# A change to a kernel

A Trainium2 kernel in Tile. Each change is traced through the code before it is run; then its result is given, and at the end why.

## The inputs

From the reference program:

~~~python
kernel_name = 'mk_recurrent_d1_jaxref_r8_0770d9'
_drawn_inputs = setup_inputs
def setup_inputs(seed: int=0):
    np.random.seed(seed)
    _w = jnp.asarray
    def _L0_attn_setup():
        import jax, jax.numpy as jnp
        import numpy as np
        K_FACTOR = 0.5
        key = jax.random.key(seed)
        k1, k2, k3, k4 = jax.random.split(key, 4)
        B, S, H, I = (1, 256, 512, 1376)
        x = jax.random.normal(k1, (B, S, H), dtype=jnp.float32)
        w_gate = jax.random.normal(k2, (I, H), dtype=jnp.float32) * 0.02
        w_up = jax.random.normal(k3, (I, H), dtype=jnp.float32) * 0.02
        w_down = jax.random.normal(k4, (H, I), dtype=jnp.float32) * 0.02
        return {'x': x, 'w_gate': w_gate, 'w_up': w_up, 'w_down': w_down}
    _L0_attn_in = _L0_attn_setup()
    def _L0_ffn_setup():
        import jax, jax.numpy as jnp
        import numpy as np
        DIM = 512
        INTER = 128
        E = 16
        GROUPS = 4
        LIM = 2
        K = 2
        SHARED_INTER = 2 * INTER
        SCALE = 1.0
        key = jax.random.key(seed)
        ks = jax.random.split(key, 16)
        def n(k, shape, s=0.02):
            return jax.random.normal(k, shape, jnp.float32) * s
        return {'x': jax.random.normal(ks[0], (1, 256, DIM), jnp.float32), 'router_w': n(ks[1], (DIM, E)), 'router_b': n(ks[2], (E,)), 'router_bias': n(ks[3], (E,), 1.0), 'ew1': n(ks[4], (E, DIM, INTER)), 'eb1': n(ks[5], (E, INTER)), 'ew2': n(ks[6], (E, DIM, INTER)), 'eb2': n(ks[7], (E, INTER)), 'ew3': n(ks[8], (E, INTER, DIM)), 'eb3': n(ks[9], (E, DIM)), 'sw1': n(ks[10], (DIM, SHARED_INTER)), 'sb1': n(ks[11], (SHARED_INTER,)), 'sw2': n(ks[12], (DIM, SHARED_INTER)), 'sb2': n(ks[13], (SHARED_INTER,)), 'sw3': n(ks[14], (SHARED_INTER, DIM)), 'sb3': n(ks[15], (DIM,))}
    _L0_ffn_in = _L0_ffn_setup()
    _d = {'L0_attn_x': _L0_attn_in['x'], 'L0_attn_w_gate': _L0_attn_in['w_gate'], 'L0_attn_w_up': _L0_attn_in['w_up'], 'L0_attn_w_down': _L0_attn_in['w_down'], 'L0_ffn_router_w': _L0_ffn_in['router_w'], 'L0_ffn_router_b': _L0_ffn_in['router_b'], 'L0_ffn_router_bias': _L0_ffn_in['router_bias'], 'L0_ffn_ew1': _L0_ffn_in['ew1'], 'L0_ffn_eb1': _L0_ffn_in['eb1'], 'L0_ffn_ew2': _L0_ffn_in['ew2'], 'L0_ffn_eb2': _L0_ffn_in['eb2'], 'L0_ffn_ew3': _L0_ffn_in['ew3'], 'L0_ffn_eb3': _L0_ffn_in['eb3'], 'L0_ffn_sw1': _L0_ffn_in['sw1'], 'L0_ffn_sb1': _L0_ffn_in['sb1'], 'L0_ffn_sw2': _L0_ffn_in['sw2'], 'L0_ffn_sb2': _L0_ffn_in['sb2'], 'L0_ffn_sw3': _L0_ffn_in['sw3'], 'L0_ffn_sb3': _L0_ffn_in['sb3']}
    _x0 = _d['L0_attn_x']
    _d['L0_attn_x'] = jax.random.normal(jax.random.fold_in(jax.random.key(seed), 1), (4, 256, 512), dtype=_x0.dtype)
    del _x0
    return _d
def setup_inputs(seed=0):
    import zlib
    import numpy as np
    out = dict(_drawn_inputs(seed))
    spreads = {}
    factors = {}
    for name, (base, spread) in spreads.items():
        noise = np.random.default_rng([zlib.crc32(name.encode()), seed]).standard_normal(out[name].shape)
        drawn = base * np.exp(spread * noise) if base else spread * noise
        out[name] = jnp.asarray(drawn.astype(out[name].dtype))
    for name, factor in factors.items():
        out[name] = (out[name] * factor).astype(out[name].dtype)
    return out
~~~

## The kernel

This version passes the check below.

~~~python
from contextlib import ExitStack
import concourse.bass as bass
import concourse.tile as tile
from concourse import mybir
from concourse.bass import ts
from concourse.masks import make_identity
from concourse._compat import with_exitstack
F32 = mybir.dt.float32
F16 = mybir.dt.float16
BF16 = mybir.dt.bfloat16
I32 = mybir.dt.int32
AF = mybir.ActivationFunctionType
ALU = mybir.AluOpType
AX = mybir.AxisListType
PSUM = bass.MemoryType.PSUM
DRAM = bass.MemoryType.DRAM
P = 128
H = 512
HC = H // P
I = 1376
IC = (I + P - 1) // P
K_DROP = I // 2
N_TOK = 1024
HALF = 512
TPH = HALF // P
E = 16
NG = 4
EPG = E // NG
NCH = E + 2
EPS = 1e-5
NEG = -3.0e38
COLS = [(0, 512), (512, 512), (1024, I - 1024)]
@with_exitstack
def swiglu_topk_gated_by_moe_kernel(
    ctx: ExitStack,
    tc: tile.TileContext,
    x: bass.AP,
    wg: bass.AP,
    wu: bass.AP,
    wd: bass.AP,
    wexp: bass.AP,
    bcols: bass.AP,
    b3: bass.AP,
    rw: bass.AP,
    rb: bass.AP,
    rbias: bass.AP,
    out: bass.AP,
):
    nc = tc.nc
    const = ctx.enter_context(tc.tile_pool(name="const", bufs=1))
    big = ctx.enter_context(tc.tile_pool(name="big", bufs=1))
    rows = ctx.enter_context(tc.tile_pool(name="rows", bufs=1))
    work = ctx.enter_context(tc.tile_pool(name="work", bufs=2))
    small = ctx.enter_context(tc.tile_pool(name="small", bufs=2))
    route = ctx.enter_context(tc.tile_pool(name="route", bufs=1))
    dram = ctx.enter_context(tc.tile_pool(name="dram", bufs=2, space=DRAM))
    ps = ctx.enter_context(tc.tile_pool(name="ps", bufs=4, space=PSUM))
    ps_y = ctx.enter_context(tc.tile_pool(name="ps_y", bufs=4, space=PSUM))
    def psum(name):
        return ps.tile([P, 512], F32, tag="mm", name=name)
    NT = N_TOK // P
    x_sb = big.tile([P, NT, H], F32, tag="x", name="x_sb")
    for t in range(NT):
        nc.sync.dma_start(x_sb[:, t, :], x[ts(t, P), :])
    wg_sb = big.tile([P, HC, I], F32, tag="wg", name="wg_sb")
    for c in range(HC):
        nc.sync.dma_start(wg_sb[:, c, :], wg[ts(c, P), :])
    rw_sb = const.tile([P, HC, E], F32, tag="rw", name="rw_sb")
    nc.gpsimd.dma_start(rw_sb, rw)
    rb_sb = const.tile([P, E], F32, tag="rb", name="rb_sb")
    nc.gpsimd.dma_start(rb_sb, rb.partition_broadcast(P))
    rbias_sb = const.tile([P, E], F32, tag="rbias", name="rbias_sb")
    nc.gpsimd.dma_start(rbias_sb, rbias.partition_broadcast(P))
    bcols_sb = const.tile([P, 2 * NCH], F32, tag="bcols", name="bcols_sb")
    nc.gpsimd.dma_start(bcols_sb, bcols)
    b3_sb = const.tile([E + 1, H], F32, tag="b3", name="b3_sb")
    nc.gpsimd.dma_start(b3_sb, b3)
    wu_sb = big.tile([P, HC, I], F32, tag="wu", name="wu_sb")
    wd_sb = big.tile([P, IC, H], F32, tag="wd", name="wd_sb")
    def load_down_weights():
        for c in range(HC):
            nc.gpsimd.dma_start(wu_sb[:, c, :], wu[ts(c, P), :])
        full = I // P
        nc.gpsimd.dma_start(
            wd_sb[:, :full, :], wd[: full * P, :].rearrange("(c p) h -> p c h", p=P)
        )
        nc.gpsimd.dma_start(wd_sb[: I - full * P, full, :], wd[full * P :, :])
    ident = const.tile([P, P], F32, tag="ident", name="ident")
    make_identity(nc, ident)
    eps_sb = const.tile([P, 1], F32, tag="eps", name="eps_sb")
    nc.vector.memset(eps_sb, EPS)
    order = const.tile([P, E], F32, tag="order", name="order")
    nc.gpsimd.iota(
        order, [[-1, E]], base=E, channel_multiplier=0, allow_small_or_imprecise_dtypes=True
    )
    ones = const.tile([P, I], BF16, tag="ones", name="ones")
    nc.gpsimd.memset(ones, 1.0)
    xnT = big.tile([P, HC, N_TOK], F32, tag="xnT", name="xnT")
    mv = const.tile([P, NT, 2], F32, tag="mv", name="mv")
    rstd = const.tile([P, NT], F32, tag="rstd", name="rstd")
    def layernorm(half):
        t0 = half * TPH
        for t in range(t0, t0 + TPH):
            st = small.tile([P, 6], F32, tag="st", name=f"st{t}")
            nc.vector.bn_stats(st, x_sb[:, t, :])
            nc.vector.bn_aggr(mv[:, t, :], st)
        r = rstd[:, t0 : t0 + TPH]
        var = mv[:, t0 : t0 + TPH, 1]
        ve = small.tile([P, TPH], F32, tag="ve", name=f"ve{half}")
        nc.vector.tensor_single_scalar(ve, var, EPS, ALU.add)
        sd = small.tile([P, TPH], F32, tag="sd", name=f"sd{half}")
        nc.scalar.activation(sd, var, AF.Sqrt, bias=eps_sb)
        r0 = small.tile([P, TPH], F32, tag="r0", name=f"r0_{half}")
        nc.vector.reciprocal(r0, sd)
        q = small.tile([P, TPH], F32, tag="q", name=f"q{half}")
        nc.vector.tensor_mul(q, r0, r0)
        nc.vector.tensor_mul(q, q, ve)
        nc.vector.tensor_scalar(q, q, -0.5, 1.5, ALU.mult, ALU.add)
        nc.vector.tensor_mul(r, r0, q)
        for t in range(t0, t0 + TPH):
            xn = work.tile([P, H], F32, tag="h", name=f"xn{t}", bufs=3)
            nc.vector.tensor_scalar(
                xn, x_sb[:, t, :], mv[:, t, 0:1], rstd[:, t : t + 1], ALU.subtract, ALU.mult
            )
            pt = psum(f"pt{t}")
            for c in range(HC):
                nc.tensor.transpose(pt[:, ts(c, P)], xn[:, ts(c, P)], ident)
            nc.scalar.copy(xnT[:, :, ts(t, P)], pt.rearrange("p (c n) -> p c n", c=HC))
    def bc(ap, n):
        return ap.unsqueeze(2).to_broadcast([P, TPH, n])
    def top2(v, n, tag):
        w = order[:, E - n :].unsqueeze(1).to_broadcast([P, TPH, n])
        marks = []
        for step in range(2):
            m = route.tile([P, TPH], F32, tag="tm", name=f"tm{tag}{step}")
            nc.vector.tensor_reduce(m, v, AX.X, ALU.max)
            pr = route.tile([P, TPH, n], F32, tag=f"pr{n}", name=f"pr{tag}{step}")
            nc.vector.tensor_tensor(pr, v, bc(m, n), ALU.is_equal)
            nc.vector.tensor_tensor(pr, pr, w, ALU.mult)
            f = route.tile([P, TPH], F32, tag="tf", name=f"tf{tag}{step}")
            nc.vector.tensor_reduce(f, pr, AX.X, ALU.max)
            oh = route.tile([P, TPH, n], F32, tag=f"oh{n}_{step}", name=f"oh{tag}{step}")
            nc.vector.tensor_tensor(oh, pr, bc(f, n), ALU.is_equal)
            marks.append(oh)
            if step == 0:
                v2 = route.tile([P, TPH, n], F32, tag=f"v2{n}", name=f"v2{tag}")
                nc.vector.scalar_tensor_tensor(v2, oh, NEG, v, ALU.mult, ALU.add)
                v = v2
        both = route.tile([P, TPH, n], F32, tag=f"both{n}", name=f"both{tag}")
        nc.vector.tensor_add(both, marks[0], marks[1])
        return both
    def router(half):
        t0 = half * TPH
        pl = psum(f"pl{half}")
        lv = pl[:, : TPH * E].rearrange("p (t e) -> p t e", t=TPH)
        for j in range(TPH):
            for c in range(HC):
                nc.tensor.matmul(
                    lv[:, j, :],
                    xnT[:, c, ts(t0 + j, P)],
                    rw_sb[:, c, :],
                    start=(c == 0),
                    stop=(c == HC - 1),
                )
        lg = route.tile([P, TPH, E], F32, tag="lg", name=f"lg{half}")
        nc.vector.tensor_tensor(
            lg, lv, rb_sb.unsqueeze(1).to_broadcast([P, TPH, E]), ALU.add
        )
        mx = route.tile([P, TPH], F32, tag="mx", name=f"mx{half}")
        nc.vector.tensor_reduce(mx, lg, AX.X, ALU.max)
        nc.vector.tensor_tensor(lg, lg, bc(mx, E), ALU.subtract)
        sc = route.tile([P, TPH, E], F32, tag="sc", name=f"sc{half}")
        nc.scalar.activation(sc, lg, AF.Exp)
        sm = route.tile([P, TPH], F32, tag="sm", name=f"sm{half}")
        nc.vector.tensor_reduce(sm, sc, AX.X, ALU.add)
        nc.vector.reciprocal(sm, sm)
        nc.vector.tensor_tensor(sc, sc, bc(sm, E), ALU.mult)
        nc.vector.tensor_tensor(
            sc, sc, rbias_sb.unsqueeze(1).to_broadcast([P, TPH, E]), ALU.add
        )
        gm = route.tile([P, TPH, NG], F32, tag="gm", name=f"gm{half}")
        nc.vector.tensor_reduce(
            gm, sc.rearrange("p t (g e) -> p t g e", g=NG), AX.X, ALU.max
        )
        keep = top2(gm, NG, f"g{half}")
        nc.vector.tensor_scalar(keep, keep, -1.0, -NEG, ALU.add, ALU.mult)
        mk = route.tile([P, TPH, E], F32, tag="mk", name=f"mk{half}")
        nc.vector.tensor_tensor(
            mk.rearrange("p t (g e) -> p (t g) e", g=NG),
            sc.rearrange("p t (g e) -> p (t g) e", g=NG),
            keep.rearrange("p t g -> p (t g)").unsqueeze(2).to_broadcast([P, TPH * NG, EPG]),
            ALU.add,
        )
        gate = top2(mk, E, f"e{half}")
        nc.vector.tensor_mul(gate, gate, sc)
        pg = psum(f"pg{half}")
        for j in range(TPH):
            nc.tensor.transpose(pg[:E, ts(j, P)], gate[:, j, :], ident)
        gT = small.tile([E + 1, HALF], F32, tag="gT", name=f"gT{half}")
        nc.vector.memset(gT, 1.0)
        nc.vector.tensor_copy(gT[:E, :], pg[:E, :])
        gd = dram.tile([E, HALF], F32, tag="gd", name=f"gd{half}")
        nc.sync.dma_start(gd, gT[:E, :])
        return gT, gd
    def gate_proj(t):
        s = rows.tile([P, I], F32, tag="s", name=f"s{t}", bufs=5)
        a = rows.tile([P, I], F32, tag="a", name=f"a{t}", bufs=4)
        for lo, n in COLS:
            pz = psum(f"pz{t}_{lo}")
            for c in range(HC):
                nc.tensor.matmul(
                    pz[:, :n],
                    xnT[:, c, ts(t, P)],
                    wg_sb[:, c, lo : lo + n],
                    start=(c == 0),
                    stop=(c == HC - 1),
                )
            nc.scalar.activation(s[:, lo : lo + n], pz[:, :n], AF.Silu)
        nc.vector.tensor_single_scalar(
            a.bitcast(I32), s.bitcast(I32), 0x7FFFFFFF, ALU.bitwise_and
        )
        return s, a
    class Search:
        def __init__(self, tiles, on_act, name):
            self.tiles, self.on_act, self.name = tiles, on_act, name
            self.cand = small.tile([P, len(tiles)], I32, tag=f"cand{on_act}", name=f"cand{name}")
            nc.vector.memset(self.cand.bitcast(F32), 2.0)
            self.bit = 30
        def count(self, i, cnt, c):
            junk = work.tile([P, I], BF16, tag="junk_d", name=f"jd{self.name}_{i}", bufs=1)
            nc.vector.tensor_scalar(
                junk, self.tiles[i], c, None, ALU.is_lt, ALU.add, accum_out=cnt
            )
        def step(self):
            b = self.bit
            if b < 0:
                return
            self.bit -= 1
            n = len(self.tiles)
            cnt = small.tile([P, n], F32, tag=f"cnt{self.on_act}", name=f"cnt{self.name}_{b}")
            cf = self.cand.bitcast(F32)
            for i in range(n):
                if self.on_act:
                    junk = work.tile([P, I], BF16, tag="junk_a", name=f"ja{self.name}_{b}_{i}", bufs=1)
                    nc.scalar.activation(
                        junk,
                        self.tiles[i],
                        AF.Sign,
                        bias=cf[:, i : i + 1],
                        scale=-1.0,
                        accum_out=cnt[:, i : i + 1],
                    )
                else:
                    self.count(i, cnt[:, i : i + 1], cf[:, i : i + 1])
            most = float(2 * (K_DROP - 1) - I if self.on_act else K_DROP - 1)
            flip = small.tile([P, n], I32, tag=f"flip{self.on_act}", name=f"flip{self.name}_{b}")
            nc.vector.tensor_scalar(flip, cnt, most, float(2**b), ALU.is_gt, ALU.mult)
            if b:
                nc.vector.scalar_tensor_tensor(
                    self.cand, flip, 1 << (b - 1), self.cand, ALU.bitwise_or, ALU.bitwise_xor
                )
            else:
                nc.vector.tensor_tensor(self.cand, self.cand, flip, ALU.bitwise_xor)
        def finish(self):
            while self.bit >= 0:
                self.step()
            n = len(self.tiles)
            if self.on_act:
                one = small.tile([P, n], I32, tag="one", name=f"one{self.name}")
                nc.vector.memset(one, 1)
                nxt = small.tile([P, n], I32, tag="nxt", name=f"nxt{self.name}")
                nc.vector.tensor_tensor(nxt, self.cand, one, ALU.add)
                cnt = small.tile([P, n], F32, tag="cntx", name=f"cntx{self.name}")
                for i in range(n):
                    self.count(i, cnt[:, i : i + 1], nxt.bitcast(F32)[:, i : i + 1])
                up = small.tile([P, n], I32, tag="up", name=f"up{self.name}")
                nc.vector.tensor_single_scalar(up, cnt, float(K_DROP - 1), ALU.is_le)
                nc.vector.tensor_tensor(self.cand, self.cand, up, ALU.add)
            return self.cand.bitcast(F32)
    def drop_smallest(t, s, a, thr):
        junk = work.tile([P, I], BF16, tag="junk_d", name=f"jl{t}", bufs=1)
        below = small.tile([P, 1], F32, tag="below", name=f"below{t}")
        nc.vector.tensor_scalar(junk, a, thr, None, ALU.is_lt, ALU.add, accum_out=below)
        nc.vector.tensor_single_scalar(below, below, float(-K_DROP), ALU.add)
        eq = work.tile([P, I], F16, tag="eq", name=f"eq{t}", bufs=1)
        nc.vector.tensor_scalar(eq, a, thr, None, ALU.is_equal)
        run = work.tile([P, I], F16, tag="run", name=f"run{t}", bufs=1)
        nc.vector.tensor_tensor_scan(run, ones, eq, below, ALU.mult, ALU.add)
        nc.vector.scalar_tensor_tensor(eq, run, 0.0, eq, ALU.is_gt, ALU.mult)
        nc.vector.scalar_tensor_tensor(run, a, thr, eq, ALU.is_gt, ALU.max)
        nc.gpsimd.tensor_tensor(s, s, run, ALU.mult)
    def load_expert(half, e):
        w = work.tile([P, 3 * H], F32, tag="wexp", name=f"wexp{half}_{e}")
        nc.sync.dma_start(w, wexp[e])
        return w
    def moe(half, gT, gd, each):
        cols = slice(half * HALF, (half + 1) * HALF)
        y = []
        for j in range(TPH):
            py = ps_y.tile([P, H], F32, tag="y", name=f"py{half}_{j}")
            nc.tensor.matmul(py, gT[:, ts(j, P)], b3_sb, start=True, stop=False)
            y.append(py)
        def up(e):
            w = load_expert(half, e)
            gb = None
            if e < E:
                gb = work.tile([P, HALF], F32, tag="gb", name=f"gb{half}_{e}", bufs=3)
                nc.sync.dma_start(gb, gd[e].partition_broadcast(P))
            pa, pb = psum(f"pa{half}_{e}"), psum(f"pb{half}_{e}")
            for k, pk in enumerate((pa, pb)):
                for c in range(HC):
                    nc.tensor.matmul(
                        pk,
                        w[:, k * H + c * P : k * H + (c + 1) * P],
                        xnT[:, c, cols],
                        start=(c == 0),
                        stop=(c == HC - 1),
                    )
            h = work.tile([P, HALF], F32, tag="h", name=f"h{half}_{e}", bufs=3)
            nc.scalar.activation(h, pa, AF.Silu, bias=bcols_sb[:, e : e + 1])
            nc.vector.scalar_tensor_tensor(
                h, pb, bcols_sb[:, NCH + e : NCH + e + 1], h, ALU.add, ALU.mult
            )
            if gb is not None:
                nc.gpsimd.tensor_tensor(h, h, gb, ALU.mult)
            return w, h
        def down(e, w, h):
            for j in range(TPH):
                nc.tensor.matmul(
                    y[j], h[:, ts(j, P)], w[:, 2 * H :], start=False, stop=(e == NCH - 1)
                )
        prev = None
        for e in range(NCH):
            cur = up(e)
            each(e)
            if prev is not None:
                down(e - 1, *prev)
            prev = cur
        down(NCH - 1, *prev)
        g = []
        for j in range(TPH):
            gj = work.tile([P, H], F32, tag="g", name=f"g{half}_{j}", bufs=TPH)
            nc.scalar.activation(gj, y[j], AF.Silu)
            g.append(gj)
        return g
    def up_down(t, s, g):
        for lo, n in COLS:
            pu = psum(f"pu{t}_{lo}")
            for c in range(HC):
                nc.tensor.matmul(
                    pu[:, :n],
                    xnT[:, c, ts(t, P)],
                    wu_sb[:, c, lo : lo + n],
                    start=(c == 0),
                    stop=(c == HC - 1),
                )
            nc.vector.tensor_mul(s[:, lo : lo + n], s[:, lo : lo + n], pu[:, :n])
        sT = work.tile([P, IC, P], F32, tag="sT", name=f"sT{t}", bufs=1)
        for c0 in range(0, IC, 4):
            n = min(4, IC - c0)
            pt = psum(f"ps{t}_{c0}")
            for c in range(c0, c0 + n):
                w = min(P, I - c * P)
                nc.tensor.transpose(pt[:w, ts(c - c0, P)], s[:, c * P : c * P + w], ident)
            full = min(n, I // P - c0)
            nc.scalar.copy(
                sT[:, c0 : c0 + full, :],
                pt[:, : full * P].rearrange("p (c n) -> p c n", c=full),
            )
            if full < n:
                w = I - (c0 + full) * P
                nc.scalar.copy(sT[:w, c0 + full, :], pt[:w, ts(full, P)])
        po = psum(f"po{t}")
        for c in range(IC):
            w = min(P, I - c * P)
            nc.tensor.matmul(
                po, sT[:w, c, :], wd_sb[:w, c, :], start=(c == 0), stop=(c == IC - 1)
            )
        nc.vector.tensor_mul(g, po, g)
        nc.gpsimd.tensor_tensor(g, g, x_sb[:, t, :], ALU.add)
        nc.sync.dma_start(out[ts(t, P), :], g)
    for half in range(2):
        layernorm(half)
    load_down_weights()
    routed = [router(half) for half in range(2)]
    S, A = {}, {}
    def half_moe(half):
        t0 = half * TPH
        searches = [
            Search([A[t0], A[t0 + 1]], False, f"d{half}"),
            Search([A[t0 + 2], A[t0 + 3]], True, f"a{half}"),
        ]
        def each(e):
            if e < E:
                for _ in range(2):
                    for q in searches:
                        q.step()
            elif e == E:
                for i, q in enumerate(searches):
                    thr = q.finish()
                    for k in range(2):
                        t = t0 + 2 * i + k
                        drop_smallest(t, S[t], A[t], thr[:, k : k + 1])
        return moe(half, *routed[half], each)
    for t in range(TPH):
        S[t], A[t] = gate_proj(t)
    g0 = half_moe(0)
    for j in range(TPH):
        up_down(j, S[j], g0[j])
        S[TPH + j], A[TPH + j] = gate_proj(TPH + j)
    g1 = half_moe(1)
    for j in range(TPH):
        up_down(TPH + j, S[TPH + j], g1[j])
def _layout(inputs):
    import numpy as np
    a = {k: np.asarray(v) for k, v in inputs.items()}
    def experts(routed, shared):
        sh = shared.reshape(H, 2, P).transpose(1, 0, 2)
        w = np.concatenate([routed, sh], 0)
        return w.reshape(NCH, HC, P, P).transpose(0, 2, 1, 3).reshape(NCH, P, H)
    w3 = np.concatenate([a["L0_ffn_ew3"], a["L0_ffn_sw3"].reshape(2, P, H)], 0)
    wexp = np.concatenate(
        [
            experts(a["L0_ffn_ew1"], a["L0_ffn_sw1"]),
            experts(a["L0_ffn_ew2"], a["L0_ffn_sw2"]),
            w3,
        ],
        2,
    )
    bcols = np.concatenate(
        [
            a["L0_ffn_eb1"],
            a["L0_ffn_sb1"].reshape(2, P),
            a["L0_ffn_eb2"],
            a["L0_ffn_sb2"].reshape(2, P),
        ],
        0,
    ).T
    arrays = {
        "x": a["L0_attn_x"].reshape(N_TOK, H),
        "wg": a["L0_attn_w_gate"].T,
        "wu": a["L0_attn_w_up"].T,
        "wd": a["L0_attn_w_down"].T,
        "wexp": wexp,
        "bcols": bcols,
        "b3": np.concatenate([a["L0_ffn_eb3"], a["L0_ffn_sb3"][None]], 0),
        "rw": a["L0_ffn_router_w"].reshape(HC, P, E).transpose(1, 0, 2),
        "rb": a["L0_ffn_router_b"],
        "rbias": a["L0_ffn_router_bias"],
    }
    return {k: np.ascontiguousarray(v) for k, v in arrays.items()}
def kernel(**inputs):
    import concourse.bacc as _bacc
    import concourse.tile as _tile
    from concourse import mybir as _mybir
    from concourse.bass_utils import run_bass_kernel_spmd as _run
    nc = _bacc.Bacc("TRN2", target_bir_lowering=False, num_devices=1)
    arrays, args = {}, []
    for name, a in _layout(inputs).items():
        arrays[f"in_{name}_dram"] = a
        args.append(
            nc.dram_tensor(f"in_{name}_dram", a.shape, _mybir.dt.from_np(a.dtype), kind="ExternalInput").ap()
        )
    args.append(nc.dram_tensor("out_0_dram", (N_TOK, H), F32, kind="ExternalOutput").ap())
    with _tile.TileContext(nc) as tc:
        swiglu_topk_gated_by_moe_kernel(tc, *args)
    r = _run(nc, [arrays], core_ids=[0])
    return r.results[0]["out_0_dram"].reshape(inputs["L0_attn_x"].shape)
~~~

## The check

Each version is built for the chip and then run in the instruction-level simulator with its race detector on. The run must end, and the outputs must be finite and agree with the reference within bounds. A version can fail by a data race, a semaphore race, a deadlock, NaN or inf, wrong values, a read of memory that it has not written, or a refusal by the build. The simulator fills memory that was never written with NaN and refuses most reads of bytes that still belong to an earlier tile. Tile gives a tile its slot at its first write; tiles of one tag take their slots in the order in which the code first writes them, while other ready work may be reordered; a deadlock over slots is found when the kernel is built.

## Change 1, to the kernel above

~~~diff
--- before.py
+++ after.py
@@ -30,8 +30,17 @@
 EPS = 1e-5
 NEG = -3.0e38
 COLS = [(0, 512), (512, 512), (1024, I - 1024)]
+AIM = K_DROP + 3.5
+C0 = 0.78
+DENS = 0.6135
+NEAR = 3.6**2
+ON_DVE = 2
+GAINS = (1.0, 1.0, 0.5, 0.5)
+ROW_BUFS = 5
+SLOTS = 2
+GW = I + E
 @with_exitstack
-def swiglu_topk_gated_by_moe_kernel(
+def general_path(
     ctx: ExitStack,
     tc: tile.TileContext,
     x: bass.AP,
@@ -411,6 +420,471 @@
     g1 = half_moe(1)
     for j in range(TPH):
         up_down(TPH + j, S[TPH + j], g1[j])
+@with_exitstack
+def quick_path(
+    ctx: ExitStack,
+    tc: tile.TileContext,
+    x: bass.AP,
+    wg: bass.AP,
+    wu: bass.AP,
+    wd: bass.AP,
+    wexp: bass.AP,
+    bcols: bass.AP,
+    b3: bass.AP,
+    rw: bass.AP,
+    rb: bass.AP,
+    rbias: bass.AP,
+    out: bass.AP,
+    flag: bass.AP,
+):
+    nc = tc.nc
+    NT = N_TOK // P
+    const = ctx.enter_context(tc.tile_pool(name="const", bufs=1))
+    big = ctx.enter_context(tc.tile_pool(name="big", bufs=1))
+    rows = ctx.enter_context(tc.tile_pool(name="rows", bufs=1))
+    work = ctx.enter_context(tc.tile_pool(name="work", bufs=2))
+    small = ctx.enter_context(tc.tile_pool(name="small", bufs=2))
+    route = ctx.enter_context(tc.tile_pool(name="route", bufs=1))
+    dram = ctx.enter_context(tc.tile_pool(name="dram", bufs=1, space=DRAM))
+    ps = ctx.enter_context(tc.tile_pool(name="ps", bufs=8, space=PSUM))
+    def psum(name):
+        return ps.tile([P, 512], F32, tag="mm", name=name)
+    def load_x(t, again=""):
+        xt = work.tile([P, H], F32, tag="x", name=f"x{again}{t}", bufs=3)
+        nc.sync.dma_start(xt, x[ts(t, P), :])
+        return xt
+    wg_sb = big.tile([P, IC * H], F32, tag="wgd", name="wg_sb")[:, : HC * GW].rearrange(
+        "p (c n) -> p c n", c=HC
+    )
+    wg_v = wg.rearrange("(c p) n -> p c n", p=P)
+    def load_wg(k):
+        lo, n = COLS[k]
+        nc.sync.dma_start(wg_sb[:, :, lo : lo + n], wg_v[:, :, lo : lo + n])
+    X = {0: load_x(0)}
+    load_wg(0)
+    for t in range(1, 4):
+        X[t] = load_x(t)
+    load_wg(1)
+    nc.sync.dma_start(wg_sb[:, :, I:], rw)
+    load_wg(2)
+    rb_sb = const.tile([P, E], F32, tag="rb", name="rb_sb")
+    nc.gpsimd.dma_start(rb_sb, rb.partition_broadcast(P))
+    rbias_sb = const.tile([P, E], F32, tag="rbias", name="rbias_sb")
+    nc.gpsimd.dma_start(rbias_sb, rbias.partition_broadcast(P))
+    bcols_sb = const.tile([P, 2 * NCH], F32, tag="bcols", name="bcols_sb")
+    nc.gpsimd.dma_start(bcols_sb, bcols)
+    b3_sb = const.tile([E + 1, H], F32, tag="b3", name="b3_sb")
+    nc.gpsimd.dma_start(b3_sb, b3)
+    ident = const.tile([P, P], F32, tag="ident", name="ident")
+    make_identity(nc, ident)
+    eps_sb = const.tile([P, 1], F32, tag="eps", name="eps_sb")
+    nc.vector.memset(eps_sb, EPS)
+    ones = const.tile([P, P], F32, tag="ones", name="ones")
+    nc.gpsimd.memset(ones, 1.0)
+    def iota(n, step, base, mult, name):
+        v = const.tile([P, n], F32, tag=name, name=name)
+        nc.gpsimd.iota(
+            v, [[step, n]], base=base, channel_multiplier=mult, allow_small_or_imprecise_dtypes=True
+        )
+        return v
+    order = iota(E, -1, E, 0, "order")
+    iota8 = iota(8, 1, K_DROP, 0, "iota8")
+    rowid = iota(3, 1, 3 * P * E, 3, "rowid")
+    expid = iota(1, 0, E, 0, "expid")
+    xnT = big.tile([P, HC, N_TOK], F32, tag="xnT", name="xnT")
+    mv = const.tile([P, NT, 2], F32, tag="mv", name="mv")
+    rstd = const.tile([P, NT], F32, tag="rstd", name="rstd")
+    def layernorm(t0, n):
+        for t in range(t0, t0 + n):
+            st = small.tile([P, 6], F32, tag="st", name=f"st{t}")
+            nc.vector.bn_stats(st, X[t])
+            nc.vector.bn_aggr(mv[:, t, :], st)
+        r = rstd[:, t0 : t0 + n]
+        var = mv[:, t0 : t0 + n, 1]
+        ve = small.tile([P, n], F32, tag="ve", name=f"ve{t0}")
+        nc.vector.tensor_single_scalar(ve, var, EPS, ALU.add)
+        sd = small.tile([P, n], F32, tag="sd", name=f"sd{t0}")
+        nc.scalar.activation(sd, var, AF.Sqrt, bias=eps_sb)
+        r0 = small.tile([P, n], F32, tag="r0", name=f"r0_{t0}")
+        nc.vector.reciprocal(r0, sd)
+        q = small.tile([P, n], F32, tag="q", name=f"q{t0}")
+        nc.vector.tensor_mul(q, r0, r0)
+        nc.vector.tensor_mul(q, q, ve)
+        nc.vector.tensor_scalar(q, q, -0.5, 1.5, ALU.mult, ALU.add)
+        nc.vector.tensor_mul(r, r0, q)
+        for t in range(t0, t0 + n):
+            xn = work.tile([P, H], F32, tag="xn", name=f"xn{t}")
+            nc.vector.tensor_scalar(
+                xn, X[t], mv[:, t, 0:1], rstd[:, t : t + 1], ALU.subtract, ALU.mult
+            )
+            pt = psum(f"pt{t}")
+            for c in range(HC):
+                nc.tensor.transpose(pt[:, ts(c, P)], xn[:, ts(c, P)], ident)
+            nc.scalar.copy(xnT[:, :, ts(t, P)], pt.rearrange("p (c n) -> p c n", c=HC))
+    lg = route.tile([P, NT, E], F32, tag="lg", name="lg")
+    asum = const.tile([P, NT], F32, tag="asum", name="asum")
+    S, A = {}, {}
+    def gate(t, k):
+        lo, n = COLS[k]
+        w = n + E if k == 2 else n
+        if k == 0:
+            S[t] = rows.tile([P, I], F32, tag=f"s{t}", name=f"s{t}")
+        pz = psum(f"pz{t}_{lo}")
+        for c in range(HC):
+            nc.tensor.matmul(
+                pz[:, :w],
+                xnT[:, c, ts(t, P)],
+                wg_sb[:, c, lo : lo + w],
+                start=(c == 0),
+                stop=(c == HC - 1),
+            )
+        nc.scalar.activation(S[t][:, lo : lo + n], pz[:, :n], AF.Silu)
+        if k == 2:
+            nc.vector.tensor_tensor(lg[:, t, :], pz[:, n : n + E], rb_sb, ALU.add)
+    def absolute(t):
+        A[t] = row(f"a{t}")[:, :I]
+        nc.scalar.activation(A[t], S[t], AF.Abs, accum_out=asum[:, t : t + 1])
+    def row(name):
+        return rows.tile([P, IC * P], F32, tag="row", name=name, bufs=ROW_BUFS)
+    bad = const.tile([P, NT + 1], F32, tag="bad", name="bad")
+    class Search:
+        def __init__(self, t0, n):
+            self.t0, self.n = t0, n
+            self.c = small.tile([P, n], F32, tag="c", name=f"c{t0}")
+            mean = asum[:, t0 : t0 + n]
+            nc.vector.tensor_single_scalar(self.c, mean, C0 / I, ALU.mult)
+            self.slope = small.tile([P, n], F32, tag="slope", name=f"slope{t0}")
+            nc.vector.tensor_single_scalar(self.slope, mean, -1.0 / (DENS * I * I), ALU.mult)
+        def step(self, k):
+            t0, n = self.t0, self.n
+            d = small.tile([P, n], F32, tag="d", name=f"d{t0}_{k}")
+            for i in range(n):
+                c, cnt = self.c[:, i : i + 1], d[:, i : i + 1]
+                if i < ON_DVE:
+                    junk = work.tile([P, I], BF16, tag="junk_d", name=f"jd{t0}_{k}_{i}", bufs=1)
+                    nc.vector.tensor_scalar(
+                        junk, A[t0 + i], c, None, ALU.is_lt, ALU.add, accum_out=cnt
+                    )
+                else:
+                    junk = work.tile([P, I], BF16, tag="junk_a", name=f"ja{t0}_{k}_{i}", bufs=1)
+                    nc.scalar.activation(
+                        junk, A[t0 + i], AF.Sign, bias=c, scale=-1.0, accum_out=cnt
+                    )
+            nc.vector.tensor_single_scalar(d[:, :ON_DVE], d[:, :ON_DVE], -AIM, ALU.add)
+            nc.vector.tensor_scalar(
+                d[:, ON_DVE:], d[:, ON_DVE:], 0.5, I / 2 - AIM, ALU.mult, ALU.add
+            )
+            m = small.tile([P, n], F32, tag="m", name=f"m{t0}_{k}")
+            nc.vector.tensor_mul(m, d, d)
+            nc.vector.scalar_tensor_tensor(m, m, NEAR, self.slope, ALU.is_gt, ALU.mult)
+            nc.vector.scalar_tensor_tensor(d, d, GAINS[k], m, ALU.mult, ALU.mult)
+            nc.vector.tensor_add(self.c, self.c, d)
+        def last(self, i0, i1):
+            t0, n = self.t0, self.n
+            if i0 == 0:
+                self.cnt = small.tile([P, n], F32, tag="cnt", name=f"cnt{t0}")
+                self.v = small.tile([P, n, 8], F32, tag="v", name=f"v{t0}")
+            for i in range(i0, i1):
+                w = rows.tile([P, I], F32, tag="w", name=f"w{t0 + i}")
+                nc.vector.tensor_scalar(
+                    w, A[t0 + i], self.c[:, i : i + 1], None, ALU.is_lt, ALU.add,
+                    accum_out=self.cnt[:, i : i + 1],
+                )
+                nc.vector.scalar_tensor_tensor(
+                    w, A[t0 + i], self.c[:, i : i + 1], A[t0 + i], ALU.is_lt, ALU.mult
+                )
+                nc.vector.max(self.v[:, i, :], w)
+        def thresholds(self):
+            t0, n = self.t0, self.n
+            def b8(ap):
+                return ap.unsqueeze(2).to_broadcast([P, n, 8])
+            hit = small.tile([P, n, 8], F32, tag="hit", name=f"hit{t0}")
+            nc.vector.tensor_tensor(
+                hit, iota8.unsqueeze(1).to_broadcast([P, n, 8]), b8(self.cnt), ALU.is_equal
+            )
+            nc.vector.tensor_mul(hit, hit, self.v)
+            self.thr = small.tile([P, n], F32, tag="thr", name=f"thr{t0}")
+            nc.vector.tensor_reduce(self.thr, hit, AX.X, ALU.add)
+            nc.vector.tensor_tensor(hit, self.v, b8(self.thr), ALU.is_gt)
+            over = small.tile([P, n], F32, tag="over", name=f"over{t0}")
+            nc.vector.tensor_reduce(over, hit, AX.X, ALU.add)
+            nc.vector.scalar_tensor_tensor(
+                over, over, float(K_DROP), self.cnt, ALU.add, ALU.is_equal
+            )
+            nc.vector.scalar_tensor_tensor(over, self.thr, 0.0, over, ALU.is_gt, ALU.mult)
+            nc.vector.tensor_scalar(bad[:, t0 : t0 + n], over, -1.0, 1.0, ALU.mult, ALU.add)
+        def mask(self, i):
+            t = self.t0 + i
+            nc.vector.scalar_tensor_tensor(
+                S[t], A[t], self.thr[:, i : i + 1], S[t], ALU.is_gt, ALU.mult
+            )
+    def expert_tiles(name):
+        w12 = work.tile([P, 2 * H], F32, tag="w12", name=f"w12{name}")
+        w3 = work.tile([P, H], F32, tag="w3", name=f"w3{name}", bufs=4)
+        return w12, w3
+    def bc(ap, n):
+        return ap.unsqueeze(2).to_broadcast([P, NT, n])
+    def top2(v, n, tag):
+        w = order[:, E - n :].unsqueeze(1).to_broadcast([P, NT, n])
+        marks = []
+        for step in range(2):
+            m = route.tile([P, NT], F32, tag="tm", name=f"tm{tag}{step}")
+            nc.vector.tensor_reduce(m, v, AX.X, ALU.max)
+            pr = route.tile([P, NT, n], F32, tag=f"pr{n}", name=f"pr{tag}{step}")
+            nc.vector.tensor_tensor(pr, v, bc(m, n), ALU.is_equal)
+            nc.vector.tensor_tensor(pr, pr, w, ALU.mult)
+            f = route.tile([P, NT], F32, tag="tf", name=f"tf{tag}{step}")
+            nc.vector.tensor_reduce(f, pr, AX.X, ALU.max)
+            oh = route.tile([P, NT, n], F32, tag=f"oh{n}_{step}", name=f"oh{tag}{step}")
+            nc.vector.tensor_tensor(oh, pr, bc(f, n), ALU.is_equal)
+            marks.append(oh)
+            if step == 0:
+                v2 = route.tile([P, NT, n], F32, tag=f"v2{n}", name=f"v2{tag}")
+                nc.vector.scalar_tensor_tensor(v2, oh, NEG, v, ALU.mult, ALU.add)
+                v = v2
+        both = route.tile([P, NT, n], F32, tag=f"both{n}", name=f"both{tag}")
+        nc.vector.tensor_add(both, marks[0], marks[1])
+        return both
+    def scores():
+        mx = route.tile([P, NT], F32, tag="mx", name="mx")
+        nc.vector.tensor_reduce(mx, lg, AX.X, ALU.max)
+        nc.vector.tensor_tensor(lg, lg, bc(mx, E), ALU.subtract)
+        sc = route.tile([P, NT, E], F32, tag="sc", name="sc")
+        nc.scalar.activation(sc, lg, AF.Exp)
+        sm = route.tile([P, NT], F32, tag="sm", name="sm")
+        nc.vector.tensor_reduce(sm, sc, AX.X, ALU.add)
+        nc.vector.reciprocal(sm, sm)
+        nc.vector.tensor_tensor(sc, sc, bc(sm, E), ALU.mult)
+        nc.vector.tensor_tensor(
+            sc, sc, rbias_sb.unsqueeze(1).to_broadcast([P, NT, E]), ALU.add
+        )
+        return sc
+    def router():
+        sc = scores()
+        gm = route.tile([P, NT, NG], F32, tag="gm", name="gm")
+        nc.vector.tensor_reduce(
+            gm, sc.rearrange("p t (g e) -> p t g e", g=NG), AX.X, ALU.max
+        )
+        keep = top2(gm, NG, "g")
+        nc.vector.tensor_scalar(keep, keep, -1.0, -NEG, ALU.add, ALU.mult)
+        mk = route.tile([P, NT, E], F32, tag="mk", name="mk")
+        nc.vector.tensor_tensor(
+            mk.rearrange("p t (g e) -> p (t g) e", g=NG),
+            sc.rearrange("p t (g e) -> p (t g) e", g=NG),
+            keep.rearrange("p t g -> p (t g)").unsqueeze(2).to_broadcast([P, NT * NG, EPG]),
+            ALU.add,
+        )
+        both = top2(mk, E, "e")
+        pc = psum("pc")
+        nc.tensor.matmul(
+            pc[:, : NT * E], ones, both.rearrange("p t e -> p (t e)"), start=True, stop=True
+        )
+        use = route.tile([P, E], F32, tag="use", name="use")
+        nc.vector.tensor_reduce(
+            use, pc[:, : NT * E].rearrange("p (t e) -> p e t", t=NT), AX.X, ALU.add
+        )
+        nc.vector.scalar_tensor_tensor(use, use, 0.0, order, ALU.is_gt, ALU.mult)
+        first = route.tile([P, 8], F32, tag="first", name="first")
+        nc.vector.max(first, use)
+        nc.vector.tensor_single_scalar(
+            bad[:, NT : NT + 1], first[:, SLOTS : SLOTS + 1], 0.0, ALU.is_gt
+        )
+        back = route.tile([P, SLOTS], F32, tag="back", name="back")
+        nc.vector.tensor_single_scalar(back, first[:, :SLOTS], -3.0 * P, ALU.mult)
+        wrow = route.tile([P, SLOTS, 3], I32, tag="wrow", name="wrow")
+        for j in range(SLOTS):
+            nc.vector.tensor_scalar(wrow[:, j, :], rowid, back[:, j : j + 1], None, ALU.add)
+        grow = route.tile([P, SLOTS], I32, tag="grow", name="grow")
+        nc.vector.tensor_scalar(
+            grow, first[:, :SLOTS], -1.0, expid[:, 0:1], ALU.mult, ALU.add
+        )
+        gates = both
+        nc.vector.tensor_mul(gates, both, sc)
+        gT = route.tile([E + 1, N_TOK], F32, tag="gT", name="gT")
+        nc.vector.memset(gT, 1.0)
+        for half in range(2):
+            pg = psum(f"pg{half}")
+            for j in range(4):
+                nc.tensor.transpose(pg[:E, ts(j, P)], gates[:, 4 * half + j, :], ident)
+            nc.vector.tensor_copy(gT[:E, ts(half, 512)], pg[:E, :])
+        gd = dram.tile([E, N_TOK], F32, tag="gd", name="gd")
+        nc.sync.dma_start(gd, gT[:E, :])
+        slots = []
+        for j in range(SLOTS):
+            w = expert_tiles(f"slot{j}")
+            for k, part in enumerate((w[0][:, :H], w[0][:, H:], w[1])):
+                nc.gpsimd.indirect_dma_start(
+                    out=part,
+                    out_offset=None,
+                    in_=wexp.rearrange("e p (k h) -> (e p k) h", k=3),
+                    in_offset=bass.IndirectOffsetOnAxis(ap=wrow[:, j, k : k + 1], axis=0),
+                )
+            gb = rows.tile([P, N_TOK], F32, tag=f"gb{j}", name=f"gb{j}")
+            nc.gpsimd.indirect_dma_start(
+                out=gb,
+                out_offset=None,
+                in_=gd,
+                in_offset=bass.IndirectOffsetOnAxis(ap=grow[:, j : j + 1], axis=0),
+            )
+            mark = route.tile([P, E], F32, tag="mark", name=f"mark{j}")
+            nc.vector.tensor_scalar(mark, use, first[:, j : j + 1], None, ALU.is_equal)
+            b = route.tile([P, 2], F32, tag=f"bs{j}", name=f"bs{j}")
+            for k in range(2):
+                tmp = route.tile([P, E], F32, tag="btmp", name=f"btmp{j}{k}")
+                nc.vector.scalar_tensor_tensor(
+                    tmp, bcols_sb[:, k * NCH : k * NCH + E], 1.0, mark, ALU.mult, ALU.mult,
+                    accum_out=b[:, k : k + 1],
+                )
+            slots.append((w, b[:, 0:1], b[:, 1:2], gb))
+        return gT, slots
+    def up(t):
+        for lo, n in COLS:
+            pu = psum(f"pu{t}_{lo}")
+            for c in range(HC):
+                nc.tensor.matmul(
+                    pu[:, :n],
+                    xnT[:, c, ts(t, P)],
+                    wu_sb[:, c, lo : lo + n],
+                    start=(c == 0),
+                    stop=(c == HC - 1),
+                )
+            nc.vector.tensor_mul(S[t][:, lo : lo + n], S[t][:, lo : lo + n], pu[:, :n])
+    def expert(name, w, b1, b2, gb):
+        h = rows.tile([P, N_TOK], F32, tag=f"h{name}", name=f"h{name}")
+        for half in range(2):
+            cols = ts(half, 512)
+            pa, pb = psum(f"pa{name}_{half}"), psum(f"pb{name}_{half}")
+            for k, pk in enumerate((pa, pb)):
+                for c in range(HC):
+                    nc.tensor.matmul(
+                        pk,
+                        w[0][:, k * H + c * P : k * H + (c + 1) * P],
+                        xnT[:, c, cols],
+                        start=(c == 0),
+                        stop=(c == HC - 1),
+                    )
+            nc.scalar.activation(h[:, cols], pa, AF.Silu, bias=b1)
+            nc.vector.scalar_tensor_tensor(h[:, cols], pb, b2, h[:, cols], ALU.add, ALU.mult)
+            if gb is not None:
+                nc.gpsimd.tensor_tensor(h[:, cols], h[:, cols], gb[:, cols], ALU.mult)
+        return w[1], h
+    def finish(t, gT, ex):
+        xt = load_x(t, "r")
+        py = psum(f"py{t}")
+        nc.tensor.matmul(py, gT[:, ts(t, P)], b3_sb, start=True, stop=False)
+        for i, (w, h) in enumerate(ex):
+            nc.tensor.matmul(
+                py, h[:, ts(t, P)], w, start=False, stop=(i == len(ex) - 1)
+            )
+        g = work.tile([P, H], F32, tag="xn", name=f"g{t}")
+        nc.scalar.activation(g, py, AF.Silu)
+        s = S[t]
+        sT = row(f"sT{t}").rearrange("p (c n) -> p c n", c=IC)
+        for c0 in range(0, IC, 4):
+            n = min(4, IC - c0)
+            pt = psum(f"ps{t}_{c0}")
+            for c in range(c0, c0 + n):
+                w = min(P, I - c * P)
+                nc.tensor.transpose(pt[:w, ts(c - c0, P)], s[:, c * P : c * P + w], ident)
+            full = min(n, I // P - c0)
+            nc.scalar.copy(
+                sT[:, c0 : c0 + full, :],
+                pt[:, : full * P].rearrange("p (c n) -> p c n", c=full),
+            )
+            if full < n:
+                w = I - (c0 + full) * P
+                nc.scalar.copy(sT[:w, c0 + full, :], pt[:w, ts(full, P)])
+        po = psum(f"po{t}")
+        for c in range(IC):
+            w = min(P, I - c * P)
+            nc.tensor.matmul(
+                po, sT[:w, c, :], wd_sb[:w, c, :], start=(c == 0), stop=(c == IC - 1)
+            )
+        nc.vector.tensor_mul(g, po, g)
+        nc.gpsimd.tensor_tensor(g, g, xt, ALU.add)
+        nc.sync.dma_start(out[ts(t, P), :], g)
+    layernorm(0, 2)
+    layernorm(2, 2)
+    for t in range(4, NT):
+        X[t] = load_x(t)
+    shared = []
+    for e in range(E, NCH):
+        w = expert_tiles(f"shared{e}")
+        nc.sync.dma_start(w[0], wexp[e, :, : 2 * H])
+        nc.sync.dma_start(w[1], wexp[e, :, 2 * H :])
+        shared.append((w, bcols_sb[:, e : e + 1], bcols_sb[:, NCH + e : NCH + e + 1], None))
+    wu_sb = big.tile([P, HC, I], F32, tag="wu", name="wu_sb")
+    wu_v = wu.rearrange("(c p) n -> p c n", p=P)
+    for lo, n in COLS:
+        nc.sync.dma_start(wu_sb[:, :, lo : lo + n], wu_v[:, :, lo : lo + n])
+    for k in range(3):
+        for t in range(4):
+            gate(t, k)
+    layernorm(4, 4)
+    for t in range(4):
+        absolute(t)
+    qa = Search(0, 4)
+    for t in range(4, NT):
+        for k in range(3):
+            gate(t, k)
+        qa.step(t - 4)
+    wd_sb = big.tile([P, IC * H], F32, tag="wgd", name="wd_sb").rearrange(
+        "p (c n) -> p c n", c=IC
+    )
+    full = I // P
+    nc.sync.dma_start(
+        wd_sb[:, :full, :], wd[: full * P, :].rearrange("(c p) h -> p c h", p=P)
+    )
+    nc.sync.dma_start(wd_sb[: I - full * P, full, :], wd[full * P :, :])
+    ex = [expert("s0", *shared[0])]
+    qa.last(0, 4)
+    ex.append(expert("s1", *shared[1]))
+    qa.thresholds()
+    gT, routed = router()
+    for t in range(4):
+        qa.mask(t)
+        absolute(4 + t)
+        up(t)
+    qb = Search(4, 4)
+    for t in range(4, NT):
+        qb.step(t - 4)
+        up(t)
+    ex.append(expert("r0", *routed[0]))
+    qb.last(0, 4)
+    ex.append(expert("r1", *routed[1]))
+    qb.thresholds()
+    for t in range(NT):
+        if t < 4:
+            qb.mask(t)
+        finish(t, gT, ex)
+    worst = small.tile([P, 1], F32, tag="worst", name="worst")
+    nc.vector.tensor_reduce(worst, bad, AX.X, ALU.add)
+    pf = psum("pf")
+    nc.tensor.matmul(pf[:1, :1], worst, ones[:, 0:1], start=True, stop=True)
+    nc.vector.tensor_single_scalar(flag[:1, :], pf[:1, :1], 0.0, ALU.is_gt)
+def swiglu_topk_gated_by_moe_kernel(
+    tc: tile.TileContext,
+    x: bass.AP,
+    wg: bass.AP,
+    wu: bass.AP,
+    wd: bass.AP,
+    wexp: bass.AP,
+    bcols: bass.AP,
+    b3: bass.AP,
+    rw: bass.AP,
+    rb: bass.AP,
+    rbias: bass.AP,
+    out: bass.AP,
+):
+    nc = tc.nc
+    args = (x, wg, wu, wd, wexp, bcols, b3, rw, rb, rbias, out)
+    with ExitStack() as keep:
+        pool = keep.enter_context(tc.tile_pool(name="flag", bufs=1))
+        flag = pool.tile([P, 1], I32, tag="flag", name="flag")
+        quick_path(tc, *args, flag)
+        v = nc.values_load(flag[0:1, 0:1], min_val=0, max_val=1)
+        with tc.If(v > 0):
+            general_path(tc, *args)
 def _layout(inputs):
     import numpy as np
     a = {k: np.asarray(v) for k, v in inputs.items()}
~~~

### Trace

1. The diff by hunk.
 - Constants: `AIM`, `C0`, `DENS`, `NEAR`, `ON_DVE`, `GAINS`, `ROW_BUFS = 5`, `SLOTS = 2`, `GW = 1392`. The old kernel is renamed `general_path`.
 - `quick_path`, setup: new pools; tag `x` with `bufs=3`; tag `wgd` shared by `wg_sb` and `wd_sb`; PSUM tag `mm` with 8 bufs; iota tables.
 - `layernorm(t0, n)`, `gate`, `absolute`: xnT, tags `s0`..`s7`, tag `row`, `asum`.
 - `Search`: fixed-slope steps, top-8 extraction, `thresholds`, `mask`, `bad`.
 - `router`: logits, two used experts, indirect gathers, `gd` in DRAM.
 - `up`, `expert`, `finish`: wu, wd, expert tiles, output.
 - Driver: calls `layernorm(0, 2)`, `(2, 2)`, `(4, 4)`, the searches and the flag.
 - Wrapper: `flag` tile, `values_load`, `tc.If(v > 0)`, then `general_path`.

2. Space, quick path, bytes per partition.
 - big: 22528 + 16384 + 22016 = 60928.
 - rows: 8×5504 + 5×5632 + 5504 + 2×4096 + 4×4096 = 102272.
 - work: 6144 + 4096 + 2752 + 2752 + 8192 + 8192 = 32128.
 - const about 3744, small about 1344, route about 9472, with small tiles rounded to 32 bytes.
 - The total with the flag is 209920, against about 208 KiB. The Trainium skill's SBUF page gives about 208 KiB usable. It fits with about 2,900 left.

3. Space, general path, which now has the flag beside it.
 - big 99328, rows 49536, work 49408, const 6048, small 5120, route 2560, which is 212000.
 - The flag adds 32, giving 212032, with about 800 left. The quick pools close when `quick_path` returns, so the two paths do not add up. PSUM is 8 banks in either path.

4. `wg_sb` width: 4 × 1392 = 5568 elements in a 5632-element tile. `load_wg(2)` writes columns 1024..1375 and the `rw` load writes 1376..1391. `gate(t, 2)` reads 1024..1391, so every byte read is written. `wd_sb` in the same slot is first written after the gates in code order, which lets `wg_sb` go first.

5. Tag `x`, first tiles. The writes are `nc.sync.dma_start(xt, x[ts(t, P), :])`. X0, X1, X2 take the three slots. X3 needs a slot back.
 - Who releases X0? Its last reader is the `xn` instruction of `layernorm(0, 2)`.
 - That instruction reads `rstd[:, 0:1]`, made from `mv[:, 0:2, 1]`, so it needs the statistics of tiles 0 and 1 only. Both are loaded.
 - X0 is therefore released and X3 loads. `layernorm(2, 2)` needs X2 and X3, which both fit.

6. Tag `x`, second group. The loop `for t in range(4, NT): X[t] = load_x(t)` makes X4, X5, X6, X7. X1, X2 and X3 are released by the first two layernorms, so X4, X5, X6 take the three slots. Can X7 get one?
 - X7 needs the release of X4, X5 or X6.
 - The reads of X4 are `nc.vector.bn_stats(st, X[t])` and then the `xn` line with `mv[:, t, 0:1], rstd[:, t : t + 1]`.
 - In `layernorm(4, 4)`, `var = mv[:, t0 : t0 + n, 1]` is `mv[:, 4:8, 1]`. The lines for `ve`, `sd`, `r0`, `q` and `nc.vector.tensor_mul(r, r0, q)` each act on all four columns at once.
 - `rstd[:, 4:5]` is thus written by one instruction that depends on `mv[:, 7, :]`, which needs `bn_stats` on X7, which needs X7's DMA.

7. The cycle written out: DMA of X7 → waits for a slot from X4, X5 or X6 → the `xn` read of that tile → `tensor_mul(r, r0, q)` over columns 4..7 → `bn_aggr` of tile 7 → DMA of X7. Does anything break it?
 - Reordering ready work does not help: none of `xn4`, `xn5`, `xn6` is ready before statistics 7.
 - No other tile holds tag `x` at that point. The reloads `load_x(t, "r")` come later in code, in `finish`.
 - The explicit `bufs=3` in `load_x` overrides the pool's 2, and no line gives four. The general path keeps all of x in one `x_sb` tile, so it never meets this.
 - Nothing closes the suspicion. Four tiles must be live at once in three slots.

8. Tag `row`. A0..A3 and A4 fill five slots. In the loop `qa.mask(t)` is the last read of A[t], and `absolute(4 + t)` follows, so A5 takes a slot freed by `mask(0)`. After `mask(3)` one slot is free for sT0, and `qb.mask(t)` frees one before each sT up to sT3. That rotation works.

9. Search arithmetic. On ACT the accumulated Sign is 2·cnt − I, and `0.5*d + I/2 - AIM` gives cnt − 691.5. Staying still means |d| ≤ 3.6, so cnt is 688..695. Entry j of the top eight below c has rank cnt − j, and `iota8` = 688 + j equals cnt at j = cnt − 688, the rank-688 value. A miss makes `bad` 1 and the flag takes the general path. The values are sound.

10. Masks and products. `up(4..7)` runs before `qb.mask`, but A4..A7 are taken by `absolute` before `up`, and the mask multiplies S afterwards, which commutes. `finish(4)` comes after all four `qb.mask` calls.

11. Router indices. `order[e]` = 16 − e. `wrow` = 6144 + 3p + k − 384(16 − e) = 384e + 3p + k, a row of the `(e p k) h` view. `grow` = 16 − (16 − e) = e. Tag `w12` has two buffers: the slot gathers wait for the shared experts `s0` and `s1`, which need only xnT and the loads. Those waits end.

12. Operand legality. GpSimd sees only SBUF operands in its `tensor_tensor` calls; the PSUM reads are on vector and scalar, as the Trainium skill's PSUM page requires. The flag is written by vector from PSUM as 4-byte data into SBUF.

13. Weighing. Space, operands and indices show no earlier refusal. The slot cycle of tag `x` in `layernorm(4, 4)` holds on every schedule, since it is a data dependence against a slot count, and slot deadlocks are found while the kernel is built. The forecast is a deadlock before any value is computed.

Verdict before the run: it deadlocks (chance of passing: 3 in 100).

### Result

The version deadlocked.

~~~text
DeadlockException: Deadlock detected!
Tile x7_198 (needed by I-199, InstDMACopy from kernel.py::454) is waiting for a slot of tag 'x' of pool 'work' (bufs=3); all of that tag's slots are held by x4_192, x5_194, x6_196.
Tile wd_sb_503 (needed by I-504, InstDMACopy from kernel.py::835) is waiting for a slot of tag 'wgd' of pool 'big' (bufs=1); all of that tag's slots are held by wg_sb_82.
If the tiles on a line above must be live at the same time, raise bufs= for their tag or give some of them another tag.
  line 939, in kernel: with _tile.TileContext(nc) as tc:
~~~

## Trying a fix

Steps 6 and 7 found this: `x7_198` waits while `x4_192`, `x5_194` and `x6_196` hold the three slots. The `wd_sb_503` line follows, since `wg_sb_82` awaits gates that need xnT. Splitting `layernorm(4, 4)` into pairs ends the cycle without more space.

~~~diff
--- before.py
+++ after.py
@@ -821,5 +821,6 @@
         for t in range(4):
             gate(t, k)
-    layernorm(4, 4)
+    layernorm(4, 2)
+    layernorm(6, 2)
     for t in range(4):
         absolute(t)
~~~

The first pair needs statistics of X4 and X5 only, so their `xn` reads finish and X7 gets a slot. The second pair then needs X6 and X7, both loadable. Arithmetic per column is unchanged, names stay distinct, and the SBUF total stays at 209920 of about 208 KiB. The remaining risk is a second fault hidden behind the deadlock, in the gathers or in the conditional path; the trace's steps 8 to 12 found none. Chance of passing: 87 in 100.

The patched version passed the check.

The run confirms that the split ends the deadlock over both tags and that the outputs agree with the reference in the simulator; the patched version was not run on a chip. The patch cures the fault. It gives up one batched statistic over four tiles, now done in two passes. Raising `bufs=` in `load_x` to four is another place to mend, at 2048 bytes per partition more.

## Why change 1 failed

The rule is a dependence cycle over slots: every tile that one batched instruction depends on, and that is read again after it, needs a slot at the same time. It follows from the code, where `nc.vector.tensor_mul(r, r0, q)` writes the whole group's columns before any `xn` read. Before the change `x_sb` held all of x in one tile, so batching four statistics needed no rotating slot.

On a chip. The build stops while the instructions are being ordered, so no program exists and nothing reaches a chip.

The trace in hindsight. The forecast before the first run was right. Steps 6 and 7 decided it: they name the tile that waits and its three holders, and they add the batched `rstd` write, which the message does not name and the code shows. The space totals of steps 2 and 3 recount to 209920 and 212032.

Step 11 is false where it says "Those waits end": the second half of `expert("s0", ...)` reads xnT columns 512 to 1023, filled by the blocked `layernorm(4, 4)`, so in the failing version they do not end. In the patched version they do.

Step 4 covers the `wgd` order but does not foresee that wd_sb is stuck behind the same cycle. The passing run also settles the question of space, since the patched version builds with the same tags and buffers. Its outputs are right for the tested inputs, but it does not show which path wrote them: a miss of the search or a third used expert would set the flag and leave the output to `general_path`.

To carry over. When whole-tensor storage becomes a rotating tag, count the tiles that a batched statistic needs before the first of them can be released, and compare that count with `bufs`; here it was four against three.
